# A change to a kernel

A Trainium2 kernel in raw Bass. Each change is traced through the code before it is run; then its result is given, and at the end why.

## The inputs

From the reference program:

~~~python
kernel_name = 'mk_lm_tower_d1_tok_ids1024_r4_bd6b4f'
~~~

The reference program's inputs, by name, type and shape:

~~~text
x: int32 [64, 128]
L0_tok_tw0: float32 [64, 256]
L0_tok_tw1: float32 [448, 256]
L0_tok_tw2: float32 [3584, 256]
L0_tok_tw3: float32 [46161, 256]
L0_tok_ts0: float32 [1, 256]
L0_tok_ts1: float32 [1, 256]
L0_tok_ts2: float32 [1, 256]
L0_tok_ts3: float32 [1, 256]
L0_attn_norm1_w: float32 [256]
L0_attn_in_proj_w: float32 [1064, 256]
L0_attn_conv_w: float32 [544, 1, 4]
L0_attn_conv_b: float32 [544]
L0_attn_A_param: float32 [8, 16]
L0_attn_dt_bias: float32 [8]
L0_attn_D_skip: float32 [8]
L0_attn_out_proj_w: float32 [256, 512]
L0_attn_out_proj_b: float32 [256]
L0_attn_norm2_w: float32 [256]
L0_attn_fc1_w: float32 [1024, 256]
L0_attn_fc1_b: float32 [1024]
L0_attn_fc2_w: float32 [256, 1024]
L0_attn_fc2_b: float32 [256]
L0_ffn_weight_int8: int8 [256, 256]
L0_ffn_weight_scale: float32 [256, 1]
L0_ffn_bias: float32 [256]
~~~

## The kernel

This version passes the check below. Parts that the changes do not touch are left out, as marked.

~~~python
from contextlib import ExitStack
import concourse.bass as bass
from concourse import mybir
from concourse.alu_op_type import AluOpType as ALU
ACT = mybir.ActivationFunctionType
AX = mybir.AxisListType
F32 = mybir.dt.float32
BF16 = mybir.dt.bfloat16
I32 = mybir.dt.int32
I8 = mybir.dt.int8
P = 128
SEQS, LEN, D = 64, 128, 256
KD = D // P
G = 4
GROUPS = SEQS // G
# ... lines 16 to 18 left out
FF = 4 * D
FT = FF // P
SMALL = 2 * NST
TAPS = 4
HG = 2
CH = 2
# ... lines 25 to 30 stand in the diff
ROWS3 = TIER3 // P
REST3 = TIER3 - ROWS3 * P
STREAM = 12
FOLD = 6
# ... lines 35 to 38 left out
RSQRT_SEED = 1597463007.0
DOWN40, DOWN80 = 2.0 ** -40, 2.0 ** -80
COLUMNS = (("a_eff", HG), ("omega", HG), ("neg_omega", HG), ("inv_a", HG), ("norm1", KD), ("norm2", KD),
           ("bc_tap", TAPS), ("bc_bias", 1), ("dt_bias", 1), ("u_tap", UT * TAPS), ("u_bias", UT), ("d_skip", UT),
           ("fc1_bias", FT), ("part0", 1), ("part1", 1), ("neg_part0", 1), ("eps6", 1), ("inv_levels", 4))
WIDTH = sum(n for _, n in COLUMNS)
class Signal:
    def __init__(self, sem, per):
        self.sem, self.per = sem, per
    def at(self, g, k=None):
        return g * self.per + (self.per if k is None else k)
def build(nc, a, out):
    with ExitStack() as ctx:
        def sb(name, shape, dt=F32):
            return ctx.enter_context(nc.sbuf_tensor(name, shape, dt))
        def sem(name):
            return ctx.enter_context(nc.semaphore(name))
        def signal(name, per):
            return Signal(sem(name), per)
        h = sb("h", [P, SEQS * D])
        w_in = sb("w_in", [P, KD, 2 * DIN + 2 * SMALL])
        w_out = sb("w_out", [P, UT, D])
        w_fc1 = sb("w_fc1", [P, KD, FF])
        w_fc2 = sb("w_fc2", [P, FT, D])
        w_q = sb("w_q", [P, KD, D], BF16)
# ... lines 64 to 67 left out
        causal = sb("causal", [P, CH, CL])
        cols = sb("cols", [P, WIDTH])
        out_b = sb("out_b", [P, D])
        fc2_b = sb("fc2_b", [P, D])
# ... lines 72 to 74 left out
        mu3 = sb("mu3", [P, SEQS])
        rs3 = sb("rs3", [P, SEQS])
# ... lines 77 to 79 left out
        for name, n in COLUMNS:
            where[name] = (sum(w for _, w in where.values()), n)
        def c(name, i=0, rows=slice(0, P)):
            return cols[rows, where[name][0] + i:where[name][0] + i + 1]
        def cn(name, rows=slice(0, P)):
            s, n = where[name]
            return cols[rows, s:s + n]
# ... lines 87 to 106 left out
        def rows(g, j=0, n=1):
            return h[:, bass.ds((g * G + j) * D, n * D)]
        with ExitStack() as part:
            def tmp(name, shape, dt=F32):
                return part.enter_context(nc.sbuf_tensor(name, shape, dt))
            ring = [tmp(f"ring{i}", [P, STREAM, D]) for i in range(RING)]
            peak = tmp("peak", [P, 3, FOLD, D])
            colmax = tmp("colmax", [P, 3, D])
            ids = tmp("ids", [P, SEQS], I32)
# ... lines 116 to 119 left out
            ts4 = tmp("ts4", [4, D])
# ... lines 121 to 146 left out
            def _(sp):
# ... lines 148 to 159 left out
            def _(pool):
# ... lines 161 to 169 left out
            def _(act):
# ... lines 171 to 190 left out
            def _(pe):
# ... lines 192 to 220 left out
            def _(dve):
# ... lines 222 to 230 left out
                dve.tensor_scalar(hot[:, :, 0], ge[:, 1, :], -1.0, 1.0, ALU.mult, ALU.add).then_inc(hot_made, 1)
                for i in (1, 2):
                    dve.tensor_tensor(hot[:, :, i], ge[:, i, :], ge[:, i + 1, :], ALU.subtract).then_inc(hot_made, 1)
# ... lines 234 to 240 left out
                dve.tensor_tensor(small[:, 2:4], small[:, 2:4], small[:, 0:2], ALU.add).then_inc(newton, 1)
# ... lines 242 to 247 left out
                def scale_tokens(upto):
                    while scaled[0] < upto:
# ... lines 250 to 252 left out
                        dve.tensor_tensor(h[:, 2 * n * D:(2 * n + 2) * D], pair_bank[n % (2 * SETS)][:, :],
                                          h[:, 2 * n * D:(2 * n + 2) * D], ALU.mult).then_inc(ts_used, 1)
# ... lines 255 to 259 left out
                for n, (_, np_, nr, tier) in enumerate(tiles):
# ... lines 261 to 307 left out
                for i in (1, 2, 3):
                    for dst, s in ((0, small[:, 12 + i:13 + i]), (1, small[:, 8 + i:9 + i])):
                        first = hot[:, :, 0] if i == 1 else tok[:, dst, :]
                        last = dve.scalar_tensor_tensor(tok[:, dst, :], hot[:, :, i], s, first, ALU.mult, ALU.add)
# ... lines 312 to 316 left out
        def sb(name, shape, dt=F32):
            return stage.enter_context(nc.sbuf_tensor(name, shape, dt))
        xr = sb("xr", [P, G, D])
        xT = sb("xT", [P, KD, TOK])
        mT = sb("mT", [P, KD, TOK])
        xl = sb("xl", [P, G, D])
        mv = sb("mv", [P, G, 2])
        st = sb("st", [P, G, 6])
        lnst = sb("lnst", [P, 8, G])
# ... lines 326 to 332 left out
        X2 = sb("X2", [P, CL, 2, LANES])
        Gs = sb("Gs", [P, CL + 1, 2, LANES])
        stp = sb("stp", [P, 2, LANES])
        rm = sb("rm", [P, CL, LANES])
        d_rep = sb("d_rep", [P, HG, TOK])
        b_rep = sb("b_rep", [P, TOK])
        c_rep = sb("c_rep", [P, TOK])
        bk = sb("bk", [P, CL, LANES])
        ends = sb("ends", [P, 4, SC])
        rm_end = sb("rm_end", [P, SC])
        Kf = sb("Kf", [P, HG * G, 3 * CL])
        Qf = sb("Qf", [P, HG, TOK])
        MT = [sb(f"MT{i}", [P, G, LEN]) for i in range(4)]
        uT = sb("uT", [P, UT, TOK])
        utok = sb("utok", [P, G, DIN])
        sq = utok[:].rearrange("p j f -> p (j f)")
        sz = sb("sz", [P, UT, TOK])
# ... lines 350 to 355 stand in the diff
        mv3 = sb("mv3", [P, G, 2])
        mx3 = sb("mx3", [P, G])
        bc_rows = nc.dram_tensor("bc_rows", (G, SMALL, LEN), F32, kind="Internal").ap()
        d_rows = nc.dram_tensor("d_rows", (G, SMALL, LEN), F32, kind="Internal").ap()
# ... lines 360 to 366 stand in the diff
        small_mm = signal("small_mm", 1)
        tap0 = signal("tap0", 1)
        dt_in = signal("dt_in", 2)
# ... lines 370 to 377 left out
        bc_ready = signal("bc_ready", 1)
        d_stored = signal("d_stored", 16)
        bc_stored = signal("bc_stored", 16)
        d_in = signal("d_in", 16 * 4 * HG)
        b_in = signal("b_in", 16 * 2 * 4)
        c_in = signal("c_in", 16 * 2 * 4)
        x_ready = signal("x_ready", 4)
        bk_ready = signal("bk_ready", HG)
        rec = signal("rec", 2 * CL)
# ... lines 387 to 389 left out
        k_ready = signal("k_ready", 3)
        q_ready = signal("q_ready", HG)
# ... lines 392 to 400 left out
        s_mm = signal("s_mm", HG)
        m_ready = signal("m_ready", HG * 4)
        y_mm = signal("y_mm", HG * 2)
        gate1 = signal("gate1", UT)
        yg_ready = signal("yg_ready", UT)
# ... lines 406 to 412 stand in the diff
        f1_mm = signal("f1_mm", FT)
        gelu = signal("gelu", FT)
        f2_mm = signal("f2_mm", FT + 1)
        hx = signal("hx", 2)
        h2_ready = signal("h2_ready", 2)
# ... lines 418 to 424 stand in the diff
            return not isinstance(g, int) or g >= n
        def chunks(ap):
            return ap.rearrange("p (s t) -> p t s", t=CL)
        def dve_quantise(dve, g):
            tk = lambda i, j: tok[:, i, bass.ds(g * G + j, 1)]
            for j in range(G):
                dve.tensor_scalar(rows(g, j), rows(g, j), tk(0, j), tk(2, j), ALU.mult, ALU.add).then_inc(quant.sem, 1)
            for j in range(G):
                dve.wait_ge(quant.sem, quant.at(g, j + 1))
                dve.tensor_scalar(rows(g, j), rows(g, j), tk(2, j), tk(1, j), ALU.subtract, ALU.mult) \
                    .then_inc(quant.sem, 1)
        def dve_row_stats(dve, g):
            dve.drain()
            for j in range(G):
                dve.bn_stats(st[:, j, :], rows(g, j))
            dve.drain()
            for j in range(G):
                dve.bn_aggr(mv[:, j, :], st[:, j, :]).then_inc(bn.sem, 1)
        def pool_norm_factors(pool, g):
            pool.wait_ge(bn.sem, bn.at(g))
            var = mv[:, :, 1]
            if since(g):
                pool.wait_ge(xr_ready.sem, xr_ready.at(g - 1))
            pool.tensor_tensor(lnst[:, 0, :], var, eps5[:], ALU.add).then_inc(ln.sem, 1)
            pool.wait_ge(ln.sem, ln.at(g, 1))
            pool.tensor_tensor(lnst[:, 1, :], lnst[:, 0, :], half[:, 0:G], ALU.pow).then_inc(ln.sem, 1)
            pool.wait_ge(ln.sem, ln.at(g, 2))
            pool.tensor_tensor(lnst[:, 2, :], lnst[:, 1, :], lnst[:, 1, :], ALU.mult).then_inc(ln.sem, 1)
            pool.wait_ge(ln.sem, ln.at(g, 3))
            pool.tensor_tensor(lnst[:, 3, :], lnst[:, 2, :], var, ALU.mult).then_inc(ln.sem, 1)
            pool.wait_ge(ln.sem, ln.at(g, 4))
            pool.tensor_tensor(lnst[:, 3, :], lnst[:, 3, :], eps6[:], ALU.add).then_inc(ln.sem, 1)
            pool.wait_ge(ln.sem, ln.at(g, 5))
# ... lines 458 to 474 stand in the diff
                pe.wait_ge(utok_ready.sem, utok_ready.at(g - 2))
            elif since(g):
                pe.wait_ge(nrm_act.sem, nrm_act.at(0, 1))
                pe.wait_ge(d_ready.sem, d_ready.at(0))
            for k in range(KD):
                for j in range(G):
                    last = pe.transpose(tb[k][:, j * LEN:(j + 1) * LEN], xr[:, j, k * P:(k + 1) * P], ident[:])
                last.then_inc(xr_T.sem, 1)
        def act_rows_T(act, g):
            if since(g):
                act.wait_ge(z_mm.sem, z_mm.at(g - 1))
            for k in range(KD):
                act.wait_ge(xr_T.sem, xr_T.at(g, k + 1))
# ... lines 488 to 492 left out
        def pe_small(pe, g):
# ... lines 494 to 498 left out
                        last = pe.matmul(tb[part][SMALL * j:SMALL * (j + 1), 0:LEN],
                                         w_in[:, k, c0:c0 + SMALL], xT[:, k, j * LEN:(j + 1) * LEN],
                                         start=(k == 0), stop=(k == KD - 1), skip_group_check=True)
# ... lines 502 to 507 stand in the diff
            act.activation(dt[:], dt_raw, ACT.Identity, bias=c("dt_bias")).then_inc(dt_in.sem, 1)
            act.activation(soft[:], dt_raw, ACT.Abs, bias=c("dt_bias")).then_inc(dt_in.sem, 1)
        def act_small_dt(act, g):
            act.wait_ge(dt_in.sem, dt_in.at(g))
            act.activation(soft[:], soft[:], ACT.Exp, scale=-1.0).then_inc(dt_act.sem, 1)
            act.wait_ge(dt_act.sem, dt_act.at(g, 1))
            act.activation(soft[:], soft[:], ACT.Ln, bias=1.0).then_inc(dt_act.sem, 1)
        def act_small_silu(act, g):
# ... lines 516 to 518 left out
            act.activation(bsq[:], bc[:], ACT.Square).then_inc(bc_sq.sem, 1)
        def act_small_norm(act, g):
            act.wait_ge(ss_mm.sem, ss_mm.at(g))
            act.activation(bsq[:], tb[1][:, LEN:2 * LEN], ACT.Identity, bias=c("eps6")).then_inc(nrm_act.sem, 1)
        def act_small_rsqrt(act, g):
# ... lines 524 to 527 left out
            act.activation(nrm[:], nrm[:], ACT.Exp, scale=-0.5).then_inc(nrm_act.sem, 1)
        def dve_conv_small(dve, g):
            dve.wait_ge(tap0.sem, tap0.at(g))
            for i in range(1, TAPS):
                if i > 1:
                    dve.wait_ge(cv.sem, cv.at(g, i - 1))
                dve.scalar_tensor_tensor(bc[:, i:], tb[0][:, 0:LEN - i], c("bc_tap", TAPS - 1 - i), bc[:, i:],
                                         ALU.mult, ALU.add).then_inc(cv.sem, 1)
# ... lines 536 to 538 left out
        def dve_d(dve, g):
            if since(g):
                dve.wait_ge(d_stored.sem, d_stored.at(g - 1))
            dve.wait_ge(dt_act.sem, dt_act.at(g))
            dve.scalar_tensor_tensor(dd[:], dt[:], 0.0, soft[:], ALU.max, ALU.add) \
                .then_inc(d_ready.sem, 1)
        def dve_bc(dve, g):
            if since(g):
                dve.wait_ge(bc_stored.sem, bc_stored.at(g - 1))
            dve.wait_ge(nrm_act.sem, nrm_act.at(g))
            dve.scalar_tensor_tensor(bcd[:], nrm[:], -0.5, nrm[:], ALU.mult, ALU.mult).then_inc(nrm_dve.sem, 1)
            dve.wait_ge(nrm_dve.sem, nrm_dve.at(g, 1))
            dve.tensor_tensor(bcd[:], bsq[:], bcd[:], ALU.mult).then_inc(nrm_dve.sem, 1)
            dve.wait_ge(nrm_dve.sem, nrm_dve.at(g, 2))
            dve.scalar_tensor_tensor(nrm[:], bcd[:], 1.5, nrm[:], ALU.add, ALU.mult).then_inc(nrm_dve.sem, 1)
            dve.wait_ge(nrm_dve.sem, nrm_dve.at(g, 3))
            dve.tensor_tensor(bcd[:], bc[:], nrm[:], ALU.mult).then_inc(bc_ready.sem, 1)
        def sp_replicate(sp, g):
            sp.wait_ge(d_ready.sem, d_ready.at(g))
            if since(g):
# ... lines 559 to 562 left out
            for hg in range(HG):
                for head in range(4):
                    row = 4 * hg + head
                    sp.dma_start(d_rep[32 * head:32 * head + 32, hg, :].rearrange("p (j t) -> p j t", j=G),
                                 d_rows[:, row:row + 1, :].rearrange("j r t -> r j t").to_broadcast([32, G, LEN])) \
                        .then_inc(d_in.sem, 16)
            sp.wait_ge(bc_ready.sem, bc_ready.at(g))
            if since(g):
# ... lines 571 to 574 left out
            if since(g):
                sp.wait_ge(bk_ready.sem, bk_ready.at(g - 1))
# ... lines 577 to 581 left out
        def act_rep(act, g, hgs):
            if hgs[0] == 0:
                if since(g):
                    act.wait_ge(rec.sem, rec.at(g - 1))
                    act.wait_ge(bk_ready.sem, bk_ready.at(g - 1))
                act.wait_ge(d_in.sem, d_in.at(g))
            for hg in hgs:
                for part, w in ((0, "omega"), (1, "neg_omega")):
                    act.activation(X2[:, :, part, hg * SC:(hg + 1) * SC], chunks(d_rep[:, hg, :]), ACT.Copy,
                                   scale=c(w, hg)).then_inc(x_ready.sem, 1)
        def dve_bk(dve, g, hg):
            if hg == 0:
                if since(g):
                    dve.wait_ge(k_ready.sem, k_ready.at(g - 1))
                dve.wait_ge(x_ready.sem, x_ready.at(g))
                dve.wait_ge(b_in.sem, b_in.at(g))
            s = slice(hg * SC, (hg + 1) * SC)
            dve.scalar_tensor_tensor(bk[:, :, s], X2[:, :, 0, s], c("inv_a", hg), chunks(b_rep[:]),
                                     ALU.mult, ALU.mult).then_inc(bk_ready.sem, 1)
        def pool_recurrence(pool, g, steps):
            if steps[0] == 0:
                if since(g):
                    pool.wait_ge(kq.sem, kq.at(g - 1))
                    pool.wait_ge(k_ready.sem, k_ready.at(g - 1))
                pool.wait_ge(x_ready.sem, x_ready.at(g))
            for t in steps:
                if t:
                    pool.wait_ge(rec.sem, rec.at(g, 2 * t))
                pool.tensor_tensor(stp[:], Gs[:, t, ::-1, :], X2[:, t, :, :], ALU.mult).then_inc(rec.sem, 1)
                pool.wait_ge(rec.sem, rec.at(g, 2 * t + 1))
                pool.tensor_tensor(Gs[:, t + 1, :, :], Gs[:, t, :, :], stp[:], ALU.add).then_inc(rec.sem, 1)
        def act_squares(act, g):
            act.wait_ge(rec.sem, rec.at(g))
            if since(g):
                act.wait_ge(y_mm.sem, y_mm.at(g - 1))
            act.activation(sq.rearrange("p (t a l) -> p t a l", t=CL, a=2), Gs[:, 1:, :, :], ACT.Square, scale=DOWN40) \
# ... lines 618 to 620 left out
        def second(ap):
            return ap.rearrange("p t (s c) -> p c s t", c=CH)[:, 1]
        def dve_keys(dve, g):
            dve.wait_ge(sq_ready.sem, sq_ready.at(g))
            sq4 = sq.rearrange("p (t a l) -> p t a l", t=CL, a=2)
            dve.tensor_tensor(rm[:], sq4[:, :, 0, :], sq4[:, :, 1, :], ALU.add).then_inc(kq.sem, 1)
            if since(g):
                dve.wait_ge(s_mm.sem, s_mm.at(g - 1))
            dve.tensor_tensor(Kf[:, :, 0:CL], first(bk[:]), first(Gs[:, 0:CL, 1, :]), ALU.mult).then_inc(k_ready.sem, 1)
            dve.tensor_tensor(Kf[:, :, 2 * CL:3 * CL], second(bk[:]), second(Gs[:, 0:CL, 1, :]), ALU.mult) \
                .then_inc(k_ready.sem, 1)
            lane0 = lambda ap: ap.rearrange("p (s c) -> p c s", c=CH)[:, 0]
            dve.wait_ge(kq.sem, kq.at(g, 1))
            dve.reciprocal(rm_end[:], lane0(rm[:, CL - 1, :])).then_inc(kq.sem, 1)
            dve.wait_ge(kq.sem, kq.at(g, 2))
            dve.scalar_tensor_tensor(ends[:, 0, :], lane0(Gs[:, CL, 1, :]), DOWN80, rm_end[:],
                                     ALU.mult, ALU.mult).then_inc(kq.sem, 1)
            dve.scalar_tensor_tensor(ends[:, 1, :], lane0(Gs[:, CL, 0, :]), DOWN80, rm_end[:],
                                     ALU.mult, ALU.mult).then_inc(kq.sem, 1)
            dve.wait_ge(c_in.sem, c_in.at(g))
            if since(g):
                dve.wait_ge(s_mm.sem, s_mm.at(g - 1))
            for hg in range(HG):
                dve.tensor_tensor(Qf[:, hg, :].rearrange("p (s t) -> p s t", t=CL),
                                  Gs[:, 1:, 0, hg * SC:(hg + 1) * SC].rearrange("p t s -> p s t"),
                                  c_rep[:].rearrange("p (s t) -> p s t", t=CL), ALU.mult).then_inc(kq.sem, 1)
# ... lines 647 to 650 left out
            dve.scalar_tensor_tensor(ends[:, 2, :], ends[:, 0, :], c("part1"), ends[:, 2, :], ALU.mult, ALU.add)
            dve.scalar_tensor_tensor(ends[:, 3, :], ends[:, 0, :], c("neg_part0"), ends[:, 3, :],
                                     ALU.mult, ALU.add).then_inc(kq.sem, 1)
            dve.wait_ge(kq.sem, kq.at(g, 8))
            t1 = sq[:, 0:2 * SC * CL].rearrange("p (a s t) -> p a s t", a=2, s=SC)
            bcast = lambda i: ends[:, i, :].unsqueeze(2).to_broadcast([P, SC, CL])
            dve.tensor_tensor(t1[:, 0], first(Gs[:, 0:CL, 1, :]), bcast(2), ALU.mult).then_inc(kq.sem, 1)
            dve.tensor_tensor(t1[:, 1], first(Gs[:, 0:CL, 0, :]), bcast(3), ALU.mult).then_inc(kq.sem, 1)
            dve.wait_ge(kq.sem, kq.at(g, 10))
            dve.tensor_tensor(t1[:, 0], t1[:, 0], t1[:, 1], ALU.add).then_inc(kq.sem, 1)
            dve.wait_ge(kq.sem, kq.at(g, 11))
            dve.tensor_tensor(Kf[:, :, CL:2 * CL], first(bk[:]), t1[:, 0], ALU.mult).then_inc(k_ready.sem, 1)
        def dve_inverse(dve, g):
            dve.reciprocal(rm[:], rm[:]).then_inc(inverted.sem, 1)
        def dve_queries(dve, g):
            dve.wait_ge(inverted.sem, inverted.at(g))
            for hg in range(HG):
                q = Qf[:, hg, :].rearrange("p (s t) -> p s t", t=CL)
                dve.scalar_tensor_tensor(q, rm[:, :, hg * SC:(hg + 1) * SC].rearrange("p t s -> p s t"), DOWN80, q,
                                         ALU.mult, ALU.mult).then_inc(q_ready.sem, 1)
        def pe_u(pe, g, tiles):
            for f in tiles:
                if since(g):
                    pe.wait_ge(gate1.sem, gate1.at(g - 1, f + 1))
                project(pe, pj[f][:, :], DIN + f * P, DIN + (f + 1) * P, u_mm.sem)
        def act_u_tap0(act, g):
            for f in range(UT):
                act.wait_ge(u_mm.sem, u_mm.at(g, f + 1))
                if since(g):
                    act.wait_ge(yg_ready.sem, yg_ready.at(g - 1, f + 1))
                act.activation(uT[:, f, :], pj[f][:, :], ACT.Identity, bias=c("u_bias", f),
                               scale=c("u_tap", f * TAPS + TAPS - 1)).then_inc(u_tap0.sem, 1)
        def dve_conv_u(dve, g, tiles):
            n = tiles[0] * (TAPS - 1)
            for i in range(1, TAPS):
                for f in tiles:
                    ps = pj[f][:, :].rearrange("p (s t) -> p s t", s=G)
                    acc = uT[:, f, :].rearrange("p (s t) -> p s t", s=G)
                    if i == 1:
                        dve.wait_ge(u_tap0.sem, u_tap0.at(g, f + 1))
                    else:
                        dve.wait_ge(u_cv.sem, u_cv.at(g, n + 1 - len(tiles)))
                    dve.scalar_tensor_tensor(acc[:, :, i:], ps[:, :, 0:LEN - i],
                                             c("u_tap", f * TAPS + TAPS - 1 - i), acc[:, :, i:],
                                             ALU.mult, ALU.add).then_inc(u_cv.sem, 1)
                    n += 1
        def u_convolved(f):
            return (TAPS - 2) * 2 + f + 1 if f < 2 else (f + 1) * (TAPS - 1)
        def act_silu_u(act, g, tiles):
            for f in tiles:
                act.wait_ge(u_cv.sem, u_cv.at(g, u_convolved(f)))
                act.activation(uT[:, f, :], uT[:, f, :], ACT.Silu).then_inc(u_ready.sem, 1)
# ... lines 703 to 705 left out
        def act_silu_z(act, g, tiles):
            if tiles[0] == 0 and since(g):
# ... lines 708 to 711 left out
        def pe_u_T(pe, g, staged, j):
            if j == 0:
                pe.wait_ge(u_ready.sem, u_ready.at(g))
                if staged is not None:
                    pe.wait_ge(nrm_act.sem, nrm_act.at(staged, 1))
                    pe.wait_ge(d_ready.sem, d_ready.at(staged))
# ... lines 718 to 722 left out
        def act_utok(act, g):
            act.wait_ge(k_ready.sem, k_ready.at(g))
            if since(g):
# ... lines 726 to 729 left out
        def dve_layer_norm(dve, g):
            dve.wait_ge(ln.sem, ln.at(g))
            if since(g):
                dve.wait_ge(hx.sem, hx.at(g - 1, 1))
                dve.wait_ge(xm_ready.sem, xm_ready.at(g - 1))
            for j in range(G):
                dve.scalar_tensor_tensor(xl[:, j, :], rows(g, j), rs1[:, bass.ds(g * G + j, 1)], out_b[:],
                                         ALU.mult, ALU.add).then_inc(xl_ready.sem, 1)
        score_bank = (tb[0], tb[1], pj[2], pj[3])
        def pe_scores(pe, g, hg):
            if hg == 0:
# ... lines 741 to 743 left out
                if since(g):
# ... lines 745 to 747 left out
            pe.wait_ge(q_ready.sem, q_ready.at(g, hg + 1))
            for j in range(G):
                for ch in range(CH):
                    for hh in range(4):
                        own = slice(32 * hh, 32 * hh + 32)
                        t = j * LEN + ch * CL
                        last = pe.matmul(score_bank[hh][:, t:t + CL], Kf[own, hg * G + j, ch * CL:ch * CL + P],
                                         Qf[own, hg, t:t + CL], start=True, stop=True)
            last.then_inc(s_mm.sem, 1)
        def dve_mask(dve, g, hg, hh):
            if hh == 0:
                dve.wait_ge(s_mm.sem, s_mm.at(g, hg + 1))
            if hg:
                dve.wait_ge(y_mm.sem, y_mm.at(g, hh // 2 + 1))
            elif since(g):
# ... lines 763 to 766 left out
        def pe_scan_out(pe, g, hg, pair):
            pe.wait_ge(m_ready.sem, m_ready.at(g, 4 * hg + (4 if hg and pair else 2 * pair + 2 + hg)))
            for j in range(G):
                for hh in (2 * pair, 2 * pair + 1):
                    head = 4 * hg + hh
# ... lines 772 to 774 left out
        def dve_skip(dve, g, tiles):
            for f in tiles:
                dve.wait_ge(y_mm.sem, y_mm.at(g, f + 1))
                dve.scalar_tensor_tensor(uT[:, f, :], uT[:, f, :], c("d_skip", f), pj[f][:, :], ALU.mult, ALU.add) \
# ... lines 779 to 784 left out
        def pe_out(pe, g):
            pe.wait_ge(m_ready.sem, m_ready.at(g))
            if since(g):
                pe.wait_ge(h2_ready.sem, h2_ready.at(g - 1))
            for n in range(2):
                for j in (2 * n, 2 * n + 1):
                    for f in range(UT):
                        if j == 0:
                            pe.wait_ge(yg_ready.sem, yg_ready.at(g, f + 1))
                        last = pe.matmul(sbk[n][:, (j % 2) * D:(j % 2 + 1) * D], sz[:, f, j * LEN:(j + 1) * LEN],
                                         w_out[:, f, :], start=(f == 0), stop=(f == UT - 1))
                last.then_inc(o_mm.sem, 1)
        def dve_x2(dve, g, n):
            dve.wait_ge(xl_ready.sem, xl_ready.at(g))
            dve.wait_ge(o_mm.sem, o_mm.at(g, n + 1))
            for j in (2 * n, 2 * n + 1):
                dve.scalar_tensor_tensor(xl[:, j, :], sbk[n][:, (j % 2) * D:(j % 2 + 1) * D],
                                         off1[:, bass.ds(g * G + j, 1)], xl[:, j, :], ALU.subtract, ALU.add) \
                    .then_inc(x2_ready.sem, 1)
        def act_sum_squares(act, g, n):
            if n == 0 and since(g):
# ... lines 806 to 833 stand in the diff
            if staged is not None:
                act.wait_ge(xr_T.sem, xr_T.at(staged))
            for j in range(G):
                act.activation(xr[:, j, :], xl[:, j, :], ACT.Copy, scale=ssq[:, 2, j:j + 1]).then_inc(xm_ready.sem, 1)
        def pe_mlp_T(pe, g):
            pe.wait_ge(xm_ready.sem, xm_ready.at(g))
            for k in range(KD):
                for j in range(G):
                    last = pe.transpose(sbk[k][:, j * LEN:(j + 1) * LEN], xr[:, j, k * P:(k + 1) * P], ident[:])
                last.then_inc(xm_T.sem, 1)
        def act_mlp_T(act, g):
            for k in range(KD):
                act.wait_ge(xm_T.sem, xm_T.at(g, k + 1))
# ... lines 847 to 859 left out
        def act_gelu(act, g, n):
# ... lines 861 to 863 left out
            elif since(g):
                act.wait_ge(f2_mm.sem, f2_mm.at(g - 1))
            act.activation(gl[n % LEAD][:], pj[n % 4][:, :], ACT.Gelu_apprx_tanh, bias=c("fc1_bias", n)) \
                .then_inc(gelu.sem, 1)
        def pe_fc2(pe, g, n):
# ... lines 869 to 871 left out
            for j in range(G):
                last = pe.matmul(sbk[j // 2][:, (j % 2) * D:(j % 2 + 1) * D], gl[n % LEAD][:, j * LEN:(j + 1) * LEN],
# ... lines 874 to 878 left out
        def pool_residual(pool, g):
            pool.wait_ge(x2_ready.sem, x2_ready.at(g))
            pool.tensor_tensor(rows(g, 0, G), rows(g, 0, G), xl[:].rearrange("p j c -> p (j c)"), ALU.add) \
                .then_inc(hx.sem, 1)
            pool.drain()
            pool.tensor_tensor(rows(g, 0, G).rearrange("p (j c) -> p j c", j=G),
                               rows(g, 0, G).rearrange("p (j c) -> p j c", j=G),
                               fc2_b[:].unsqueeze(1).to_broadcast([P, G, D]), ALU.add).then_inc(hx.sem, 1)
        def dve_h2(dve, g):
            dve.wait_ge(hx.sem, hx.at(g))
            for n in range(2):
                dve.wait_ge(f2_mm.sem, f2_mm.at(g, FT + n))
                dve.tensor_tensor(rows(g, 2 * n, 2), sbk[n][:, :], rows(g, 2 * n, 2), ALU.add) \
                    .then_inc(h2_ready.sem, 1)
        def dve_stats3(dve, g, j):
            if j == 0:
                dve.drain()
            dve.bn_stats(st3[:, j, :], rows(g, j)).then_inc(stats3.sem, 1)
        def dve_mean3(dve, g):
            dve.drain()
            for j in range(G):
                dve.bn_aggr(mv3[:, j, :], st3[:, j, :]).then_inc(bn3.sem, 1)
            dve.wait_ge(bn3.sem, bn3.at(g))
            dve.tensor_copy(mu3[:, bass.ds(g * G, G)], mv3[:, :, 0]).then_inc(mu3_ready.sem, 1)
# ... lines 903 to 934 stand in the diff
                        pe_transpose_rows(pe, g)
                    if second:
                        pe_z(pe, p, f)
                if third:
                    pe_mlp_T(pe, m)
                if first:
                    pe_small(pe, g)
                for n in range(FT + LEAD):
                    if third and n < FT:
                        pe_fc1(pe, m, n, p if second else None)
                    if second and n == FT:
                        pe_u_T(pe, p, g if first else None, 0)
                        pe_u_T(pe, p, g if first else None, 1)
                    if second and n == FT + 1:
                        pe_u_T(pe, p, g if first else None, 2)
                        pe_u_T(pe, p, g if first else None, 3)
                    if second and n == FT + 2:
                        pe_scores(pe, p, 0)
                    if third and n >= LEAD:
                        pe_fc2(pe, m, n - LEAD)
                    if first and n == 6:
                        pe_ss(pe, g)
                if second:
                    pe_scan_out(pe, p, 0, 0)
                    pe_scan_out(pe, p, 0, 1)
                    pe_scores(pe, p, 1)
                if first:
                    pe_u(pe, g, (0, 1))
                if second:
                    pe_scan_out(pe, p, 1, 0)
                    pe_scan_out(pe, p, 1, 1)
                if first:
                    pe_u(pe, g, (2, 3))
                if second:
# ... lines 969 to 975 stand in the diff
                if third:
                    act_rms_rows(act, m, g if first else None)
                if second:
# ... lines 979 to 981 left out
                if second:
                    act_silu_z(act, p, (3,))
                if third:
# ... lines 985 to 989 left out
                for n in range(FT):
                    if third:
                        act_gelu(act, m, n)
# ... lines 993 to 1029 stand in the diff
                    dve_keys(dve, p)
                    dve_inverse(dve, p)
                    dve_queries(dve, p)
# ... lines 1033 to 1038 stand in the diff
                    dve_h2(dve, m)
                if second:
                    dve_skip(dve, p, (0, 1))
                    for hh in range(4):
                        dve_mask(dve, p, 1, hh)
# ... lines 1044 to 1081 stand in the diff
                if first:
# ... lines 1083 to 1098 stand in the diff
            @block.tensor
            def _(pe):
                pe.wait_ge(w_late, 16 * len(LATE_WEIGHTS))
                pe.wait_ge(w_scaled, KD)
                pe_turn(pe)
            @block.scalar
            def _(act):
                act.wait_ge(w_late, 16 * len(LATE_WEIGHTS))
                for k in range(KD):
                    act.activation(w_fc1[:, k, :], w_fc1[:, k, :], ACT.Copy, scale=c("norm2", k)).then_inc(w_scaled, 1)
                act_turn(act)
            @block.vector
            def _(dve):
                dve.tensor_copy(Gs[:, 0, 0, :], c("part0").to_broadcast([P, LANES]))
# ... lines 1113 to 1118 stand in the diff
            def _(pool):
                pool.wait_ge(begun, 1)
                pool.wait_ge(w_late, 16 * len(LATE_WEIGHTS))
                pool_turn(pool)
        stage.close()
        with ExitStack() as part:
            def tmp(name, shape, dt=F32):
                return part.enter_context(nc.sbuf_tensor(name, shape, dt))
            f32q = [tmp(f"f32q{i}", [P, G, D]) for i in range(2)]
            whole = [tmp(f"whole{i}", [P, G, D], BF16) for i in range(2)]
            wholeT = [tmp(f"wholeT{i}", [P, KD, TOK], BF16) for i in range(2)]
            accT = [tmp(f"accT{i}", [P, KD, TOK]) for i in range(2)]
            res = [tmp(f"res{i}", [P, G, D]) for i in range(2)]
# ... lines 1132 to 1150 left out
            def twice(eng, body):
                body(0, 0, 0)
                body(1, 1, 0)
                with eng.Fori(1, GROUPS // 2) as i:
# ... lines 1155 to 1159 left out
            def _(sp):
                def store(g, b, i):
                    sp.wait_ge(res_ready.sem, res_ready.at(g))
                    sp.dma_start(out_v[:, bass.ds(g * G, G), :], res[b][:]).then_inc(stored[b].sem, 16)
                sp.dma_start(q_cols[:], a["q_cols"]).then_inc(q_cols_in, 16)
                twice(sp, store)
                for b in range(2):
                    sp.wait_ge(stored[b].sem, stored[b].at(GROUPS // 2 - 1))
            @block.tensor
            def _(pe):
# ... lines 1170 to 1192 left out
                def turn_back(g, b, i):
# ... lines 1194 to 1196 left out
                    for half in range(2):
                        for j in (0, 1):
                            for n in range(KD):
                                t = (2 * half + j) * LEN
                                last = pe.transpose(back[half][:, j * D + n * P:j * D + (n + 1) * P],
# ... lines 1202 to 1229 left out
            def _(act):
                def centre(g, b, i):
                    if later(i):
                        act.wait_ge(rounded.sem, rounded.at(g - 2))
                    act.activation(f32q[b][:, G - 1, :], rows(g, G - 1), ACT.Identity,
                                   bias=off_q[:, bass.ds(g * G + G - 1, 1)],
                                   scale=rs_q[:, bass.ds(g * G + G - 1, 1)]).then_inc(centred.sem, 1)
# ... lines 1237 to 1242 left out
                def scale(g, b, i):
                    if later(i):
                        act.wait_ge(out_T.sem, out_T.at(g - 2))
                    for n in range(KD):
                        act.wait_ge(acc_mm.sem, acc_mm.at(g, n + 1))
                        act.activation(accT[b][:, n, :], bank[2 * b + 2 + n][:, :], ACT.Identity,
                                       scale=q_cols[:, 0, n:n + 1], bias=q_cols[:, 1, n:n + 1]) \
# ... lines 1250 to 1272 left out
            def _(dve):
# ... lines 1274 to 1282 left out
                dve.tensor_scalar(rs_q[:], rs3[:], xmax[:, 3:4], None, ALU.mult).then_inc(xs_step, 1)
                dve.wait_ge(xs_step, 3)
                dve.scalar_tensor_tensor(off_q[:], mu3[:], -1.0, rs_q[:], ALU.mult, ALU.mult).then_inc(xs_step, 1)
                dve.wait_ge(q_cols_in, 16)
                dve.tensor_scalar(q_cols[:, 0, :], q_cols[:, 0, :], xmax[:, 2:3], None, ALU.mult).then_inc(xs_step, 1)
                def round_rows(g, b, i):
                    for j in range(DROWS):
                        dve.tensor_scalar(f32q[b][:, j, :], rows(g, j), mu3[:, bass.ds(g * G + j, 1)],
                                          rs_q[:, bass.ds(g * G + j, 1)], ALU.subtract, ALU.mult).then_inc(rq.sem, 1)
                    if later(i):
                        dve.wait_ge(whole_T.sem, whole_T.at(g - 2))
                    for n in range(2):
# ... lines 1295 to 1298 left out
                        dve.tensor_scalar(whole[b][:, s, :], f32q[b][:, s, :], MAGIC, MAGIC,
                                          ALU.add, ALU.subtract).then_inc(rounded.sem, 1)
# ... lines 1301 to 1325 left out
def kernel(x, L0_tok_tw0, L0_tok_tw1, L0_tok_tw2, L0_tok_tw3, L0_tok_ts0, L0_tok_ts1, L0_tok_ts2, L0_tok_ts3,
# ... lines 1327 to 1338 left out
    def rows(v):
        return np.ascontiguousarray(np.broadcast_to(v.reshape(1, -1), (P, v.size)))
# ... lines 1341 to 1347 left out
    for hg in range(HG):
# ... lines 1349 to 1392 left out
~~~

## The check

Each version is built for the chip and then run in the instruction-level simulator with its race detector on. The run must end, and the outputs must be finite and agree with the reference within bounds. A version can fail by a data race, a semaphore race, a deadlock, NaN or inf, wrong values, a read of memory that it has not written, or a refusal by the build. The simulator fills memory that was never written with NaN and refuses most reads of bytes that still belong to an earlier tile.

## Change 1, to the kernel above

~~~diff
--- before.py
+++ after.py
@@ -25,6 +25,7 @@
 CL = LEN // CH
 SC = G * CH
 LANES = HG * SC
+RMS_STEP = 46
 TIERS = [0, 64, 512, 4096, 50257]
 LEVELS = [0.0, 127.0, 31.0, 7.0]
 TIER3 = TIERS[4] - TIERS[3]
@@ -350,6 +351,8 @@
         gl = [sb(f"gl{i}", [P, TOK]) for i in range(LEAD)]
         ssq = sb("ssq", [P, 6, G])
         half = sb("half", [P, G])
+        minus = sb("minus", [P, G])
+        back3 = sb("back3", [P, G])
         eps5 = sb("eps5", [P, G])
         eps6 = sb("eps6", [P, G])
         st3 = sb("st3", [P, G, 6])
@@ -360,7 +363,7 @@
         begun = sem("begun")
         quant = signal("quant", 2 * G)
         bn = signal("bn", G)
-        ln = signal("ln", 9)
+        ln = signal("ln", 11)
         xr_ready = signal("xr_ready", G)
         xr_T = signal("xr_T", KD)
         xT_ready = signal("xT_ready", KD)
@@ -406,7 +409,7 @@
         o_mm = signal("o_mm", 2)
         x2_ready = signal("x2_ready", G)
         ssq_ready = signal("ssq_ready", G)
-        rsq = signal("rsq", 12)
+        rsq = signal("rsq", 2)
         xm_ready = signal("xm_ready", G)
         xm_T = signal("xm_T", KD)
         xmT_ready = signal("xmT_ready", KD)
@@ -418,7 +421,7 @@
         stats3 = signal("stats3", G)
         bn3 = signal("bn3", G)
         mu3_ready = signal("mu3_ready", 1)
-        ln3 = signal("ln3", 2)
+        ln3 = signal("ln3", 4)
         x3 = signal("x3", G)
         mx = signal("mx", 2)
         def since(g, n=1):
@@ -458,17 +461,21 @@
             pool.tensor_tensor(lnst[:, 4, :], lnst[:, 3, :], half[:, 0:G], ALU.pow).then_inc(ln.sem, 1)
             pool.wait_ge(ln.sem, ln.at(g, 6))
             pool.tensor_tensor(lnst[:, 6, :], lnst[:, 1, :], lnst[:, 4, :], ALU.mult).then_inc(ln.sem, 1)
+            pool.wait_ge(ln.sem, ln.at(g, 7))
+            pool.tensor_tensor(lnst[:, 7, :], lnst[:, 6, :], minus[:], ALU.mult).then_inc(ln.sem, 1)
+            pool.wait_ge(ln.sem, ln.at(g, 8))
+            pool.tensor_tensor(lnst[:, 7, :], lnst[:, 7, :], mv[:, :, 0], ALU.mult).then_inc(ln.sem, 1)
             pool.tensor_copy(rs1[:, bass.ds(g * G, G)], lnst[:, 1, :]).then_inc(ln.sem, 1)
             pool.tensor_tensor(off1[:, bass.ds(g * G, G)], mv[:, :, 0], lnst[:, 1, :], ALU.mult).then_inc(ln.sem, 1)
-        def dve_rms_rows(dve, g):
-            if since(g):
-                dve.wait_ge(xr_T.sem, xr_T.at(g - 1))
+        def act_norm_rows(act, g):
+            if since(g):
+                act.wait_ge(xr_T.sem, xr_T.at(g - 1))
             if since(g, 3):
-                dve.wait_ge(xm_T.sem, xm_T.at(g - 3))
-            dve.wait_ge(ln.sem, ln.at(g))
+                act.wait_ge(xm_T.sem, xm_T.at(g - 3))
+            act.wait_ge(ln.sem, ln.at(g))
             for j in range(G):
-                dve.tensor_scalar(xr[:, j, :], rows(g, j), mv[:, j, 0:1], lnst[:, 6, j:j + 1],
-                                  ALU.subtract, ALU.mult).then_inc(xr_ready.sem, 1)
+                act.activation(xr[:, j, :], rows(g, j), ACT.Identity, bias=lnst[:, 7, j:j + 1],
+                               scale=lnst[:, 6, j:j + 1]).then_inc(xr_ready.sem, 1)
         def pe_transpose_rows(pe, g):
             pe.wait_ge(xr_ready.sem, xr_ready.at(g))
             if since(g, 2):
@@ -502,6 +509,8 @@
             last.then_inc(small_mm.sem, 1)
         def act_small_in(act, g):
             bc_in, dt_raw = tb[0][:, 0:LEN], tb[1][:, 0:LEN]
+            if since(g):
+                act.wait_ge(bc_ready.sem, bc_ready.at(g - 1))
             act.wait_ge(small_mm.sem, small_mm.at(g))
             act.activation(bc[:], bc_in, ACT.Identity, bias=c("bc_bias"), scale=c("bc_tap", TAPS - 1)) \
                 .then_inc(tap0.sem, 1)
@@ -806,28 +815,13 @@
                 act.wait_ge(f2_mm.sem, f2_mm.at(g - 1))
             for j in (2 * n, 2 * n + 1):
                 act.wait_ge(x2_ready.sem, x2_ready.at(g, j + 1))
-                act.activation(gl[n][:, (j % 2) * D:(j % 2 + 1) * D], xl[:, j, :], ACT.Square,
+                act.activation(gl[n][:, (j % 2) * D:(j % 2 + 1) * D], xl[:, j, :], ACT.Square, scale=D ** -0.5,
                                accum_out=ssq[:, 0, j:j + 1]).then_inc(ssq_ready.sem, 1)
-        def dve_rms(dve, g):
-            dve.wait_ge(ssq_ready.sem, ssq_ready.at(g))
-            dve.tensor_scalar(ssq[:, 1, :], ssq[:, 0, :], 1.0 / D, 1e-6, ALU.mult, ALU.add).then_inc(rsq.sem, 1)
-            dve.wait_ge(rsq.sem, rsq.at(g, 1))
-            dve.tensor_scalar(ssq[:, 3, :].bitcast(I32), ssq[:, 1, :].bitcast(I32), 1, None,
-                              ALU.logical_shift_right).then_inc(rsq.sem, 1)
-            dve.wait_ge(rsq.sem, rsq.at(g, 2))
-            dve.tensor_scalar(ssq[:, 2, :].bitcast(I32), ssq[:, 3, :].bitcast(I32), -1.0, RSQRT_SEED,
-                              ALU.mult, ALU.add).then_inc(rsq.sem, 1)
-            n = 3
-            for _ in range(3):
-                dve.wait_ge(rsq.sem, rsq.at(g, n))
-                dve.scalar_tensor_tensor(ssq[:, 3, :], ssq[:, 2, :], -0.5, ssq[:, 2, :], ALU.mult, ALU.mult) \
-                    .then_inc(rsq.sem, 1)
-                dve.wait_ge(rsq.sem, rsq.at(g, n + 1))
-                dve.tensor_tensor(ssq[:, 4, :], ssq[:, 3, :], ssq[:, 1, :], ALU.mult).then_inc(rsq.sem, 1)
-                dve.wait_ge(rsq.sem, rsq.at(g, n + 2))
-                dve.scalar_tensor_tensor(ssq[:, 2, :], ssq[:, 4, :], 1.5, ssq[:, 2, :], ALU.add, ALU.mult) \
-                    .then_inc(rsq.sem, 1)
-                n += 3
+        def pool_rms(pool, g):
+            pool.wait_ge(ssq_ready.sem, ssq_ready.at(g))
+            pool.tensor_tensor(ssq[:, 1, :], ssq[:, 0, :], eps6[:], ALU.add).then_inc(rsq.sem, 1)
+            pool.wait_ge(rsq.sem, rsq.at(g, 1))
+            pool.tensor_tensor(ssq[:, 2, :], ssq[:, 1, :], half[:], ALU.pow).then_inc(rsq.sem, 1)
         def act_rms_rows(act, g, staged):
             act.wait_ge(rsq.sem, rsq.at(g))
             act.wait_ge(ssq_ready.sem, ssq_ready.at(g))
@@ -903,32 +897,42 @@
         def pool_rstd3(pool, g):
             pool.wait_ge(bn3.sem, bn3.at(g))
             if since(g):
-                pool.wait_ge(ln3.sem, ln3.at(g - 1))
+                pool.wait_ge(x3.sem, x3.at(g - 1))
             pool.tensor_tensor(lnst[:, 5, :], mv3[:, :, 1], eps5[:], ALU.add).then_inc(ln3.sem, 1)
             pool.wait_ge(ln3.sem, ln3.at(g, 1))
-            pool.tensor_tensor(rs3[:, bass.ds(g * G, G)], lnst[:, 5, :], half[:, 0:G], ALU.pow).then_inc(ln3.sem, 1)
-        def dve_max3(dve, g, staged):
-            dve.wait_ge(q_ready.sem, q_ready.at(staged))
-            dve.wait_ge(ln3.sem, ln3.at(g))
-            dve.wait_ge(mu3_ready.sem, mu3_ready.at(g))
-            tmp3 = rm[:].rearrange("p t l -> p (t l)").rearrange("p (j c) -> p j c", j=G)
+            pool.tensor_tensor(lnst[:, 5, :], lnst[:, 5, :], half[:, 0:G], ALU.pow).then_inc(ln3.sem, 1)
+            pool.wait_ge(ln3.sem, ln3.at(g, 2))
+            pool.tensor_tensor(back3[:], lnst[:, 5, :], minus[:], ALU.mult).then_inc(ln3.sem, 1)
+            pool.tensor_copy(rs3[:, bass.ds(g * G, G)], lnst[:, 5, :])
+            pool.wait_ge(ln3.sem, ln3.at(g, 3))
+            pool.tensor_tensor(back3[:], back3[:], mv3[:, :, 0], ALU.mult).then_inc(ln3.sem, 1)
+        tmp3 = rm[:].rearrange("p t l -> p (t l)").rearrange("p (j c) -> p j c", j=G)
+        def act_x3(act, g, staged):
+            act.wait_ge(q_ready.sem, q_ready.at(staged))
+            if since(g):
+                act.wait_ge(mx.sem, mx.at(g - 1, 1))
+            act.wait_ge(ln3.sem, ln3.at(g))
             for j in range(G):
-                dve.tensor_scalar(tmp3[:, j, :], rows(g, j), mu3[:, bass.ds(g * G + j, 1)],
-                                  rs3[:, bass.ds(g * G + j, 1)], ALU.subtract, ALU.mult).then_inc(x3.sem, 1)
+                act.activation(tmp3[:, j, :], rows(g, j), ACT.Identity, bias=back3[:, j:j + 1],
+                               scale=rs3[:, bass.ds(g * G + j, 1)]).then_inc(x3.sem, 1)
+        def dve_max3(dve, g):
             dve.wait_ge(x3.sem, x3.at(g))
             dve.tensor_reduce(mx3[:], tmp3, AX.X, ALU.max, apply_absolute_value=True).then_inc(mx.sem, 1)
             dve.wait_ge(mx.sem, mx.at(g, 1))
             dve.tensor_tensor(gmax[:], gmax[:], mx3[:], ALU.max).then_inc(mx.sem, 1)
         def turns(eng, turn):
-            turn(0, True, False, False, True)
-            turn(1, True, True, False, True)
-            with eng.Fori(2, GROUPS - 1) as g:
-                turn(g, True, True, True, True)
-            turn(GROUPS - 1, True, True, True, False)
-            turn(GROUPS, False, True, True, False)
-            turn(GROUPS + 1, False, False, True, False)
+            turn(0, True, False, False, False, True)
+            turn(1, True, True, False, False, True)
+            turn(2, True, True, True, False, True)
+            turn(3, True, True, True, True, True)
+            with eng.Fori(4, GROUPS - 1) as g:
+                turn(g, True, True, True, True, True)
+            turn(GROUPS - 1, True, True, True, True, False)
+            turn(GROUPS, False, True, True, True, False)
+            turn(GROUPS + 1, False, False, True, True, False)
+            turn(GROUPS + 2, False, False, False, True, False)
         def pe_turn(pe):
-            def turn(g, first, second, third, nxt):
+            def turn(g, first, second, third, fourth, nxt):
                 p, m = g - 1, g - 2
                 for f in range(UT):
                     if first and f == 2:
@@ -969,7 +973,7 @@
                     pe_out(pe, p)
             turns(pe, turn)
         def act_turn(act):
-            def turn(g, first, second, third, nxt):
+            def turn(g, first, second, third, fourth, nxt):
                 p, m = g - 1, g - 2
                 if second:
                     act_silu_z(act, p, (0, 1))
@@ -993,37 +997,44 @@
                     if second and n == 1:
                         act_squares(act, p)
                     if first and n == 2:
+                        act_rep(act, g, (0,))
+                    if first and n == 3:
+                        act_rep(act, g, (1,))
+                    if first and n == 4:
                         act_small_silu(act, g)
-                    if first and n == 4:
-                        act_rep(act, g, (0,))
-                    if first and n == 5:
-                        act_rep(act, g, (1,))
                     if first and n == 6:
                         act_small_norm(act, g)
                 if second:
                     act_utok(act, p)
                 if first:
                     act_small_rsqrt(act, g)
+                if fourth:
+                    act_x3(act, g - 3, p if second else GROUPS - 1)
                 if first:
                     act_u_tap0(act, g)
+                if nxt:
+                    act_norm_rows(act, g + 1)
                 if first:
                     act_silu_u(act, g, (0, 1))
+                    act_silu_u(act, g, (2,))
                 if second:
                     act_sum_squares(act, p, 0)
                 if first:
-                    act_silu_u(act, g, (2,))
+                    act_silu_u(act, g, (3,))
                 if second:
                     act_sum_squares(act, p, 1)
-                if first:
-                    act_silu_u(act, g, (3,))
+            act_norm_rows(act, 0)
             turns(act, turn)
         def dve_turn(dve):
-            def turn(g, first, second, third, nxt):
+            def turn(g, first, second, third, fourth, nxt):
                 p, m = g - 1, g - 2
                 if nxt:
                     dve_quantise(dve, g + 1)
                 if first:
                     dve_conv_small(dve, g)
+                if second:
+                    for hg in range(HG):
+                        dve_bk(dve, p, hg)
                 if first:
                     dve_d(dve, g)
                 if second:
@@ -1033,6 +1044,7 @@
                 if nxt:
                     dve_row_stats(dve, g + 1)
                 if second:
+                    dve_layer_norm(dve, p)
                     for hh in range(4):
                         dve_mask(dve, p, 0, hh)
                 if third:
@@ -1044,38 +1056,28 @@
                     dve_gate(dve, p, (0, 1))
                     dve_skip(dve, p, (2, 3))
                     dve_gate(dve, p, (2, 3))
+                if first:
+                    dve_conv_u(dve, g, (0, 1))
+                    dve_conv_u(dve, g, (2,))
+                if second:
+                    dve_x2(dve, p, 0)
+                if first:
+                    dve_conv_u(dve, g, (3,))
+                if second:
+                    dve_x2(dve, p, 1)
+                if first:
+                    dve_bc(dve, g)
+                if fourth:
+                    dve_max3(dve, g - 3)
                 if third:
                     for j in range(G):
                         dve_stats3(dve, m, j)
                     dve_mean3(dve, m)
-                if second:
-                    dve_layer_norm(dve, p)
-                if first:
-                    dve_conv_u(dve, g, (0, 1))
-                    dve_bc(dve, g)
-                if nxt:
-                    dve_rms_rows(dve, g + 1)
-                if second:
-                    dve_x2(dve, p, 0)
-                if first:
-                    dve_conv_u(dve, g, (2,))
-                if second:
-                    dve_x2(dve, p, 1)
-                if first:
-                    dve_conv_u(dve, g, (3,))
-                if second:
-                    dve_rms(dve, p)
-                if first:
-                    for hg in range(HG):
-                        dve_bk(dve, g, hg)
-                if third:
-                    dve_max3(dve, m, p if second else GROUPS - 1)
             dve_quantise(dve, 0)
             dve_row_stats(dve, 0)
-            dve_rms_rows(dve, 0)
             turns(dve, turn)
         def pool_turn(pool):
-            def turn(g, first, second, third, nxt):
+            def turn(g, first, second, third, fourth, nxt):
                 p, m = g - 1, g - 2
                 if third:
                     pool_residual(pool, m)
@@ -1083,16 +1085,22 @@
                     pool_recurrence(pool, g, range(0, CL // 2))
                 if nxt:
                     pool_norm_factors(pool, g + 1)
+                if first and third:
+                    pool_recurrence(pool, g, range(CL // 2, RMS_STEP))
+                    pool_rms(pool, p)
+                    pool_recurrence(pool, g, range(RMS_STEP, CL))
+                elif first:
+                    pool_recurrence(pool, g, range(CL // 2, CL))
+                if second and not (first and third):
+                    pool_rms(pool, p)
                 if third:
                     pool_rstd3(pool, m)
-                if first:
-                    pool_recurrence(pool, g, range(CL // 2, CL))
             pool_norm_factors(pool, 0)
             turns(pool, turn)
         with nc.Block() as block:
             @block.sync
             def _(sp):
-                def turn(g, first, second, third, nxt):
+                def turn(g, first, second, third, fourth, nxt):
                     if first:
                         sp_replicate(sp, g)
                 turns(sp, turn)
@@ -1113,6 +1121,7 @@
                 dve.tensor_copy(Gs[:, 0, 1, :], c("part1").to_broadcast([P, LANES]))
                 dve.memset(eps5[:], 1e-5)
                 dve.memset(eps6[:], 1e-6)
+                dve.memset(minus[:], -1.0)
                 dve.memset(half[:], -0.5).then_inc(begun, 1)
                 dve_turn(dve)
             @block.gpsimd
~~~

### Trace

**Step 1. Inventory, in diff order.**
- `RMS_STEP = 46`; new `minus`, `back3` [P, G]; `ln` 9→11, `rsq` 12→2, `ln3` 2→4.
- `pool_norm_factors`: two more ops on `lnst[:, 7]`.
- `dve_rms_rows` becomes `act_norm_rows` (ScalarE writes `xr`).
- `act_small_in`: new wait on `bc_ready`.
- `act_sum_squares`: `scale=D ** -0.5`; `dve_rms` becomes `pool_rms`.
- `pool_rstd3`: four counted ops and a copy to `rs3`; `act_x3` writes `tmp3` (= `rm`); `dve_max3` only reduces.
- `turns`: a `fourth` flag and an extra turn.
- ACT turn: `act_rep` at n=2,3, silu at n=4, new calls. DVE turn: `dve_bk` now for group p near the top, `dve_layer_norm` earlier, `dve_bc`, stats and max later. Pool turn: recurrence split around `pool_rms`. New memset of `minus`.

**Step 2. Counts.** `ln`: ops on rows 0,1,2,3,3,4,6 give 7, row 7 twice gives 9, `rs1` copy and `off1` give 11. `rsq`: 2. `ln3`: add, pow, times minus, times mean: 4; the `rs3` copy is uncounted. GpSimd cores are each strict FIFO, and the fourth op is issued after the copy, so `ln3.at(g)` covers it. Row 7 of `lnst` exists (8 rows).

**Step 3. Values and initialisation.** ScalarE's Identity gives scale*x+bias with bias = −rstd·mean, the same affine. Square with scale D^-0.5 sums to x²/D, then eps and power −0.5. The `minus` memset precedes the `half` memset that raises `begun`, for which Pool waits. All new operands lie in SBUF, and [P,1] bias and scale are legal on ScalarE.

**Step 4. Is `mv` overwritten early now that DVE no longer waits for `ln` in `dve_rms_rows`?** In turn g `dve_row_stats(g+1)` writes `mv`; Pool read it for g. `dve_conv_small(g)` waits for `tap0(g)`, after `small_mm(g)`, after the transposes, after `xr_ready(g)`, after `act.wait_ge(ln.sem, ln.at(g))`. Ordered.

**Step 5. `xr` and `lnst`.** In turn 3 `act_norm_rows(4)` waits for `xr_T.at(3)` and `xm_T.at(1)`; the latest MLP transpose is of group 1. Pool's rewrite of rows 6 and 7 waits for `xr_ready.at(g - 1)`.

**Step 6. `mv3`, `back3`, `rm`.** In turn 3 DVE runs `dve_max3(0)`, waiting for `x3(0)`, which follows `ln3.at(0)`=4, Pool's last read of `mv3`; only then does `dve_mean3(1)` write it. `pool_rstd3(1)` waits for `x3.at(0)` before touching `back3`. `act_x3(g-3)` waits for `q_ready(p)`, so the queries have finished reading `rm`, and the next `dve_keys` follows `dve_max3`, whose `mx` wait covers the reduce.

**Step 7. Does `pool_rms` inside the recurrence deadlock?** In turn 2 Pool does steps 32..45, then waits for `ssq_ready(1)`=8, from ACT's turn 2 after `dve_x2(1)`. Those need `o_mm(1)`, `xl_ready(1)` and the norm factors, already issued. `rec(2)` is needed only in turn 3. In turn 1 and turn 16 `pool_rms` runs in the separate branch. No cycle.

**Step 8. Does `act_rep` at n=2 deadlock?** It needs `bk_ready(g-1)` and `d_in(g)`. DVE supplies them from `dve_bk(p)` and `dve_d(g)`, early in turn g; `dve_bk(p)` needs `b_in(p)`, whose `bc_ready(p)` came in turn p. The exact place of `act_small_in` and `act_small_dt` is left out. The `bc` buffer is protected from the later `dve_bc` by the new wait `bc_ready.at(g - 1)`.

**Step 9. Same-engine data after moving `dve_bk`.** The new DVE order in turn g is `dve_bk(p,0)`, `dve_bk(p,1)`, `dve_d(g)`, `dve_keys(p)`. The writer is `dve.scalar_tensor_tensor(bk[:, :, s], ...).then_inc(bk_ready.sem, 1)`. The reader is `dve.tensor_tensor(Kf[:, :, 0:CL], first(bk[:]), ...)`. Which wait between them shows that `bk` has landed?
- `dve_d` waits for `d_stored(g-1)` and for `dt_act(g)`, ACT's small path, fed by `small_mm(g)`.
- `dve_keys` waits for `sq_ready.at(g)`. `act_squares(p)` needs `rec(p)` and `y_mm(p-1)`. Pool's `rec(p)` rests on `x_ready(p)`, `kq(p-1)`, `k_ready(p-1)`. None follows `bk_ready(p)`.
- ACT waits for `bk_ready(p)` only in `act_rep(g,(0,))` at n=2, after `act_squares` at n=1.
- `s_mm.at(g - 1)` concerns group p−1.
- The first `kq` wait stands after both early `Kf` products.

No DVE wait on `bk_ready(p)` or on a later DVE completion, and no drain, lies between writer and reader on these lines.

**Step 10. Was this covered before?** Before, `dve_bk(g)` stood at the end of turn g. The next turn's `dve_quantise` waits for `quant`, raised by later DVE ops, so `bk` was known complete. Entering turn 16, without quantise, `dve_max3`'s `mx` waits in turn 15 did it. The move removes that cover.

**Step 11. Can queue order close it?** The Trainium skill's VectorE page says the drain between DVE ops does not make a same-engine read-after-write safe. It also reports that one intervening DVE op removed the staleness in measurement. Here `dve_d` and the `rm` add intervene (only the add in turn 16). That weakens the case for bad values, but it is no synchronisation. The kernel itself waits across intervening ops: `dve_quantise` waits for `quant.at(g, j + 1)` with three others issued between, and `kq.at(g, 1)` is awaited after two `Kf` products. First meeting is turn 1: p=0, bytes of `bk` for all lanes, no `since` wait at all.

**Step 12. Remaining places.** `dve_layer_norm(p)` earlier still waits for `hx(m,1)` and `xm_ready(m)`. The convolution order (0,1),(2),(3) matches ACT's silu order, and tile 2 waits for count 7 after its first tap.

**Step 13. Weighing.** Counts, arithmetic and cross-engine hand-overs close. The unclosed access is `bk`, written by `dve_bk(p)` and read by `dve_keys(p)` on VectorE without a completion wait, from turn 1 onwards. A race report there is the forecast; the remaining doubt is whether the intervening ops satisfy the detector, or a left-out ACT or PE line carries an order.

Verdict before the run: it fails with a data race (chance of passing: 24 in 100).

### Result

The version failed with a data race.

~~~text
RaceCondition: Single-core race (core 0)
READ(bk) without proper synchronization with prior op WRITE(bk) which is DVE instruction #209, but this READ is only synchronized with DVE instructions through #207.
Prior Instruction I-4116 : DVE TensorScalarPtr wait:S[b_in]>=128 out=[dt.float32@bk_set:[[1024, 128], [16, 64], [1, 8]]] in=[dt.float32@X2_set:[[2048, 128], [32, 64], [1, 8]], dt.float32@cols_set+6:[[58, 128], [1, 1]], dt.float32@b_rep_set:[[512, 128], [1, 64], [64, 8]]] op0=AluOpType.mult reverse0=False op1=AluOpType.mult reverse1=False apply_transpose=False is_tensor_scalar_addr=False is_scalar_tensor_tensor=True is_tensor_tensor_scan=False negate_second_output=False  update:S[bk_ready]++1
Current Instruction I-4123 : DVE TensorTensor out=[dt.float32@Kf_set:[[1536, 128], [192, 8], [1, 64]]] in=[dt.float32@bk_set:[[1024, 128], [2, 8], [16, 64]], dt.float32@Gs_set+16:[[2080, 128], [2, 8], [32, 64]]] op=AluOpType.mult  update:S[k_ready]++1
~~~

## Trying a fix

Step 9 of the trace found this fault. I-4116, DVE #209, is `dve_bk`'s write of `bk`, with `b_in` at 128; I-4123 is the first `Kf` product in `dve_keys`, synchronised only through #207. It must wait for `bk_ready.at(g)`.

~~~diff
--- before.py
+++ after.py
@@ -636,4 +636,5 @@
             if since(g):
                 dve.wait_ge(s_mm.sem, s_mm.at(g - 1))
+            dve.wait_ge(bk_ready.sem, bk_ready.at(g))
             dve.tensor_tensor(Kf[:, :, 0:CL], first(bk[:]), first(Gs[:, 0:CL, 1, :]), ALU.mult).then_inc(k_ready.sem, 1)
             dve.tensor_tensor(Kf[:, :, 2 * CL:3 * CL], second(bk[:]), second(Gs[:, 0:CL, 1, :]), ALU.mult) \
~~~

Both `dve_bk` writes raise `bk_ready`, so `HG * (g + 1)` covers both lane halves before any of the three `Kf` products reads `bk`. The producers stand earlier on the same queue, so no cycle arises, and the next group's increments follow this wait. No count or buffer changes. The remaining risk is a second fault hidden behind this one, in the moved ScalarE and Pool work or beside a left-out line. Chance of passing: 83 in 100.

The patched version passed the check.

The run confirms that the inserted wait removes the reported race and that no further fault stops the check; the patched version was not run on a chip. The patch cures the fault: it makes VectorE wait for both `bk` writes before any of the three `Kf` products, and keeps every move of the change. It gives up only VectorE's freedom to start those products before its own writes have completed. The printed lines show no second place to mend.

## Why change 1 failed

The deciding rule: a same-engine read-after-write on VectorE needs a wait or an explicit drain; the Trainium skill's VectorE page says that the drain between ops does not make it safe. Before the change, `dve_quantise`'s wait on `quant`, or `dve_max3`'s wait on `mx`, met later VectorE completions before `dve_keys`. The page also measured that one intervening op removed the staleness, and at least the `rm` add intervenes here, so harm on a chip is unclear (not run).

The trace in hindsight. Steps 9 and 10 decided it. One detail of step 10 is too broad: turn 15 has no `dve_quantise` either, since its `nxt` is False, so before the change `bk` of group 14 was covered by `dve_max3`'s waits in turn 14 and by the `cv` wait of `dve_conv_small(15)`. The conclusion of step 10 stands. In step 11, "no `since` wait at all" fits `dve_bk(0)` and `dve_keys(0)` but not `dve_d(1)` between them, which waits for `d_stored.at(0)`. That store is of group 0, whose `dve_d(0)` ran before the `bk` writes, so the wait does not order them. The result settles the doubt of steps 11 and 13: intervening ops do not satisfy the detector, and no left-out line supplied an order. Step 8 and the `dt_act` remark in step 9 rested partly on left-out placements of `act_small_in` and `act_small_dt`. The trace named no second fault, and the patched version passed without showing one.

To carry over. When a VectorE write is moved closer to its VectorE reader, look for a wait between them that the write's own completion, or a later VectorE completion, must meet. List the waits that stood between the two before the move, since an unrelated one may have been the only cover.
